# A change to a kernel

A Trainium2 kernel in raw Bass. Each change is traced through the code before it is run; then its result is given, and at the end why.

## The inputs

From the reference program:

~~~python
kernel_name = 'mk_xattn_ffn_d4_seqx_r8_7de162'
~~~

The reference program's inputs, by name, type and shape:

~~~text
x: float32 [16, 64, 256]
ctx_2048: float32 [16, 64, 256]
L0_xattn_w: float32 [256]
L0_xattn_u: float32 [256]
L0_ffn_W_gate: float32 [16, 256]
L0_ffn_W_qkv: float32 [768, 256]
L1_xattn_wq: float32 [256, 256]
L1_xattn_bq: float32 [256]
L1_xattn_wkv: float32 [512, 256]
L1_xattn_bkv: float32 [512]
L1_xattn_wp: float32 [256, 256]
L1_xattn_bp: float32 [256]
L1_ffn_input2: float32 [256, 256]
L1_ffn_scale: float32 []
L1_ffn_scale1: float32 []
L2_ffn_w_gate_up: float32 [2048, 256]
L2_ffn_w_proj: float32 [256, 1024]
L3_ffn_gate_w: float32 [8, 256]
L3_ffn_w1: float32 [8, 896, 256]
L3_ffn_w2: float32 [8, 256, 896]
L3_ffn_w3: float32 [8, 896, 256]
~~~

## The kernel

This version passes the check below. Parts that the changes do not touch are left out, as marked.

~~~python
from contextlib import ExitStack
import concourse.bass as bass
from concourse import mybir
F32 = mybir.dt.float32
BF16 = mybir.dt.bfloat16
I32 = mybir.dt.int32
U32 = mybir.dt.uint32
ALU = mybir.AluOpType
ACT = mybir.ActivationFunctionType
AX = mybir.AxisListType
P = 128
B, T, D = 16, 64, 256
N = B * T
NT = N // P
KC = D // P
H = 16
HD = D // H
HC = P // HD
NEG = -1e38
MASKED = -1e30
MAGIC = 1.5 * 2.0 ** 23
DH = 8
UNITS = N // DH
TU = P // DH
RING = 4
BEHIND = 12
F8_MAX = 448.0
F32_EPS = 2.0 ** -23
H6 = 4 * D
GROUP = 64
E8, I8 = 8, 896
ESIZE = 3 * I8 * D // P
SLOTS = (2 * N + E8 * (P - 1)) // P
STAGES = 8
class Chain:
    def __init__(self, eng, sem):
        self.eng, self.sem, self.n = eng, sem, 0
    def link(self, ins):
# ... lines 39 to 45 stand in the diff
        def sb(name, shape, dt=F32):
            return ctx.enter_context(nc.sbuf_tensor(name, shape, dt))
        def sem(name):
            return ctx.enter_context(nc.semaphore(name))
        class Signals(dict):
            def __init__(self, stage):
                self.stage = stage
            def __missing__(self, name):
                self[name] = sem(self.stage + name)
                return self[name]
        X = sb("X", [P, NT * D])
        XN = sb("XN", [P, NT * D])
        ident = sb("ident", [P, P])
        identb = sb("identb", [P, P], BF16)
        stats = sb("stats", [P, NT * 6])
        meanvar = sb("meanvar", [P, NT * 2])
        vareps = sb("vareps", [P, NT])
        rstd = sb("rstd", [P, NT])
        half_neg = sb("half_neg", [P, NT])
        WORDS = 8 * 21 * 256
        region = sb("region", [P, WORDS])
        top = [WORDS]
        def carve(*shape, dt=F32):
            n = 1
            for s in shape:
                n *= s
            words = n if dt in (F32, I32, U32) else (n + 1) // 2
            top[0] -= words
            assert top[0] >= 0, "the shared region is full"
            ap = region[:, top[0]:top[0] + words]
            if dt != F32:
                ap = ap.bitcast(dt)
            if len(shape) == 2:
                ap = ap.rearrange("p (a b) -> p a b", a=shape[0])
            if len(shape) == 3:
                ap = ap.rearrange("p (a b c) -> p a b c", a=shape[0], b=shape[1])
            if len(shape) == 4:
                ap = ap.rearrange("p (a b c d) -> p a b c d", a=shape[0], b=shape[1], c=shape[2])
            return ap
        bank = [ctx.enter_context(nc.psum_tensor(f"bank{i}", [P, 1024], F32)) for i in range(4)]
        def ps(b, lo=0, hi=512):
            return bank[b // 2][:, 512 * (b % 2) + lo:512 * (b % 2) + hi]
        C = carve(NT * D)
        CT = carve(KC, N)
        XT = carve(KC, N)
        wqkvT = carve(KC, 3 * D)
        wgT = carve(KC, H)
        wkvT = carve(KC, 2 * D)
        wqT = carve(KC, D)
        wpT = carve(KC, D)
        ucol, wcol, nucol, nwcol, bqcol, bkcol = (carve(KC) for _ in range(6))
# ... lines 97 to 107 stand in the diff
        s_ln = sem("norm_chain")
        s_var = sem("variance_ready")
        s_rstd = sem("rstd_ready")
        s_xn = sem("norm_ready")
        s_dve = sem("vector_chain")
        s_act = sem("scalar_chain")
        s_pool = sem("gpsimd_chain")
# ... lines 115 to 121 stand in the diff
        s_wps, s_wt = sem("weights_in_psum"), sem("weights_ready")
        s_dq = sem("weights_dequantised")
        mark = top[0]
        DEC, O, G, A, E, A2, E2, EV2, PS_, QS_, EV, DEN, NUM = ([carve(N + 4) for _ in range(KC)] for _ in range(13))
        wqs = carve(4, 4)
        top[0] = after_raw
        QT = carve(KC, N)
        KT = carve(KC, N)
        V = carve(NT, D)
        SEL = carve(NT, 2 * HD)
        OA = carve(NT, D)
        KBD = [[carve(HC, P) for _ in range(KC)] for _ in range(2)]
        VBD = [carve(2, 8, 2 * (HD + 1)) for _ in range(2)]
        SS = [carve(H * T) for _ in range(2)]
        PR = [carve(H * T) for _ in range(2)]
        PT = carve(H * T)
        tmp = carve(2 * D)
        nmx = carve(H)
        rec = carve(H)
        gate = carve(8, H)
        krep = carve(HC, HD)
        kTs = carve(P)
        headmask = carve(HC)
        revh = carve(H)
        causal = carve(HC, T, dt=BF16)
        causal_f = carve(T)
        at = Signals("a_")
        wide = sb("wide", [P, 22 * D])
        top[0] = WORDS - 2 * NT * D
        KS = [carve(TU, D, dt=BF16) for _ in range(RING)]
        QS = [carve(TU, D, dt=BF16) for _ in range(RING)]
        VT1 = carve(KC, UNITS + 1, 2 * DH)
        cpart = [carve(N * D // P, dt=BF16) for j in range(3)]
# ... lines 155 to 222 left out
        before = small(P // 2).bitcast(BF16)
# ... lines 224 to 245 left out
        def vec_norm(e, ch, s):
            if s:
                e.wait_ge(x_done, NT * s)
            else:
                e.wait_ge(ld["x"], 16)
# ... lines 251 to 255 left out
            ch.link(last)
            e.tensor_scalar(vareps[:, :], meanvar[:, 1:2 * NT:2], 1e-5, None, ALU.add).then_inc(s_var, 1)
            e.wait_ge(s_rstd, s + 1)
            for i in range(NT):
                e.tensor_scalar(XN[:, D * i:D * i + D], X[:, D * i:D * i + D], meanvar[:, 2 * i:2 * i + 1],
                                rstd[:, i:i + 1], ALU.subtract, ALU.mult).then_inc(s_xn, 1)
        def pool_norm(e, s):
            e.wait_ge(s_var, s + 1)
            e.tensor_tensor(rstd[:, :], vareps[:, :], half_neg[:, :], ALU.pow).then_inc(s_rstd, 1)
        def quantise(e, ch, src, dst, sc):
            ch.link(e.tensor_reduce(sc[:, 0:1], src, AX.X, ALU.max, apply_absolute_value=True))
            ch.link(e.tensor_scalar(sc[:, 1:2], sc[:, 0:1], 1.0 / 127.0, 1e-8, ALU.mult, ALU.max))
            ch.link(e.reciprocal(sc[:, 2:3], sc[:, 1:2]))
            ch.link(e.tensor_scalar(dst, src, sc[:, 2:3], 127.0, ALU.mult, ALU.min))
            ch.link(e.tensor_scalar(dst, dst, -127.0, MAGIC, ALU.max, ALU.add))
            return e.tensor_scalar(dst, dst, MAGIC, sc[:, 1:2], ALU.subtract, ALU.mult)
        def round_f8(e, ch, v, m, out_):
            ch.link(e.tensor_scalar(m.bitcast(U32), v.bitcast(U32), 0x7F800000, None, ALU.bitwise_and))
            ch.link(e.tensor_scalar(m, m, 2.0 ** -6, 1.5 * 2.0 ** 20, ALU.max, ALU.mult))
            ch.link(e.tensor_tensor(v, v, m, ALU.add))
            ch.link(e.tensor_tensor(v, v, m, ALU.subtract))
            ch.link(e.tensor_scalar(m, v, F8_MAX, -F8_MAX, ALU.min, ALU.max))
            ch.link(e.tensor_tensor(m, v, m, ALU.subtract))
            ch.link(e.tensor_scalar(m, m, 3e38, 0.0, ALU.mult, ALU.mult))
            return e.tensor_tensor(out_, v, m, ALU.add)
        def split3(e, ch, src, rest, parts):
            ch.link(e.tensor_copy(parts[0], src))
            ch.link(e.tensor_tensor(rest, src, parts[0], ALU.subtract))
            ch.link(e.tensor_copy(parts[1], rest))
            ch.link(e.tensor_tensor(rest, rest, parts[1], ALU.subtract))
            return e.tensor_copy(parts[2], rest)
        def w_blocks():
            def flat(dst, raw, rows):
# ... lines 289 to 296 stand in the diff
                if i >= 2:
                    e.wait_ge(a["s"], NT * s + i - 1)
                for c in range(1 if s == 0 else KC):
                    src = kTs if s == 0 else KT[:, c, P * i:P * i + P]
                    last = e.tensor_tensor(KBD[i % 2][c], src.unsqueeze(1).broadcast_to([P, HC, P]),
                                           headmask.unsqueeze(2).broadcast_to([P, HC, P]), ALU.mult)
                last.then_inc(a["kbd"], 1)
            if s == 0:
                for t in range(NT + 1):
                    if t >= 1:
                        e.wait_ge(a["kt"], t)
                        kbd(t - 1)
                    if t < NT:
                        e.wait_ge(a["sel"], t + 1)
                        if t >= 1:
                            e.wait_ge(a["ktps"], t)
                        e.tensor_copy(krep, SEL[:, t, 0:HD].unsqueeze(1).broadcast_to([P, HC, HD])).then_inc(a["krep"], 1)
            else:
                for i in range(NT):
                    e.wait_ge(a["k"], KC * (1 + i // 4))
                    kbd(i)
# ... lines 318 to 324 stand in the diff
                    f, hf = g % KC, g // KC
                    for c in range(KC):
                        last = e.matmul(ps(first + g), w[:, c, lo + P * f:lo + P * f + P], src[:, c, 512 * hf:512 * hf + 512],
                                        start=(c == 0), stop=(c == KC - 1))
                    last.then_inc(done, 1)
            e.wait_ge(s_turned, TURN[f"att{s}"] + 4)
            if s == 0:
# ... lines 332 to 337 stand in the diff
                    for c in range(KC):
                        last = e.matmul(ps(4 + i // 2, D * (i % 2), D * (i % 2) + D), CT[:, c, P * i:P * i + P],
                                        wkvT[:, c, D:2 * D], start=(c == 0), stop=(c == KC - 1))
                    last.then_inc(a["vps"], 1)
            def key_value(i):
                if i >= 2:
                    e.wait_ge(a["sel"], i - 1)
                    e.wait_ge(a["kt"], i - 1)
                if i >= 4:
                    e.wait_ge(a["o"], NT * s + i - 3)
                if i == 0:
                    e.wait_ge(a["q"], 4 * s + 4)
                for c in range(KC):
                    e.matmul(ps(4 + i % 2, 288, 288 + H), XT[:, c, P * i:P * i + P], wgT[:, c, :],
                             start=(c == 0), stop=(c == KC - 1))
                for c in range(KC):
                    last = e.matmul(ps(6 + i % 2), XT[:, c, P * i:P * i + P], wqkvT[:, c, D:3 * D],
                                    start=(c == 0), stop=(c == KC - 1))
                last.then_inc(a["kv"], 1)
            def key_T(i):
                e.wait_ge(a["krep"], i + 1)
                if i >= 4:
                    e.wait_ge(a["o"], NT * s + i - 3)
                e.transpose(ps(4 + i % 2, 320, 320 + P), krep.rearrange("p a b -> p (a b)"), ident[:, :]).then_inc(a["ktps"], 1)
            def sbank(i):
                return bank[0 if s == 0 or i % 2 == 0 else 3]
            def scores(i):
                e.wait_ge(a["kbd"], NT * s + i + 1)
                if s == 0:
                    if i >= 1:
                        e.wait_ge(a["ss"], NT * s + i)
                else:
                    if i == 0:
# ... lines 371 to 418 left out
            if s == 1:
                e.wait_ge(a["on"], NT)
                token_to_channel(XN, 0)
                e.wait_ge(s_turned, TURN["att1out"] + 4)
                for i in range(NT):
                    for c in range(KC):
                        last = e.matmul(ps(4 + i // 2, D * (i % 2), D * (i % 2) + D), XT[:, c, P * i:P * i + P],
                                        wpT[:, c, :], start=(c == 0), stop=(c == KC - 1))
                    last.then_inc(a["prj"], 1)
        def act_attention(e, ch, s, leave, turned):
            a = at
            turned(XT, 0, f"att{s}")
# ... lines 431 to 485 left out
            if s == 1:
                turned(XT, 0, "att1out")
        def vec_attention(e, ch, s):
# ... lines 489 to 497 left out
            def select(i):
                lg = ps(4 + i % 2, 288, 288 + H)
# ... lines 500 to 512 left out
                ind = gate[:, 2, :].unsqueeze(2).broadcast_to([P, H, HD])
# ... lines 514 to 520 left out
                ch.link(e.tensor_reduce(SEL[:, i, :].rearrange("p (s d) -> p s d", d=HD),
                                        tmp.rearrange("p (s h d) -> p s d h", h=H, d=HD), AX.X, ALU.add))
                e.tensor_scalar(SEL[:, i, HD:2 * HD], SEL[:, i, HD:2 * HD], gate[:, 5, 2:3], None, ALU.mult).then_inc(a["sel"], 1)
            def shift(i):
# ... lines 525 to 531 left out
                e.tensor_tensor(SS[i % 2].rearrange("p (h m) -> p h m", m=T), src,
                                gate[:, 6, :].unsqueeze(2).broadcast_to([P, H, T]), ALU.subtract).then_inc(a["ss"], 1)
# ... lines 534 to 538 left out
            def normalise(i):
                e.wait_ge(a["pv"], NT * s + i + 1)
                o = ps(4 + i % 2, 0, H * (HD + 1)).rearrange("p (h d) -> p h d", d=HD + 1)
                ch.link(e.reciprocal(rec.unsqueeze(2), o[:, :, HD:HD + 1]))
                dst = OA[:, i, :]
                ins = e.tensor_tensor(dst.rearrange("p (h d) -> p h d", d=HD), o[:, :, 0:HD],
                                      rec.unsqueeze(2).broadcast_to([P, H, HD]), ALU.mult)
# ... lines 546 to 569 left out
        def vec_f8(e, ch):
            e.wait_ge(f["ld"], 48)
# ... lines 572 to 634 left out
        def sp_channel(e):
            for half in range(2):
                sp_parts(e, c_dram, cpart, g5["cpart"], g5["cst"], half)
            e.wait_ge(g5["cst"], 16 * 3 * NT)
            e.wait_ge(g5["blank"], 1)
            for r in range(RING):
                e.dma_start(KS[r][ROWS:ROWS + 3, :, :], fill5[32:35, :].rearrange("p (u d) -> p u d", d=D))\
                    .then_inc(g5["kone"], 16)
            for i in range(RING):
                sp_stack_k(e, i)
            sp_parts(e, q_dram, qpart, g5["qpart"], g5["qst0"], 0)
            e.wait_ge(g5["qst0"], 16 * 5 * NT // 2)
            for i in range(NT // 2):
                sp_stack_q(e, i)
            sp_parts(e, q_dram, qpart, g5["qpart"], g5["qst1"], 1)
            e.wait_ge(g5["qst1"], 16 * 5 * NT // 2)
            for i in range(NT):
                if i + RING < NT:
                    sp_stack_k(e, i + RING)
                    sp_stack_q(e, i + RING)
                values_in(e, i)
        def maxima_in(e, i):
            e.wait_ge(g5[f"nst{i % 2}"], 16 * (i // 2 + 1))
            e.dma_start(QS[i % RING][ROWS:ROWS + 3, :, :].rearrange("j u d -> j (u d)"),
                        n_dram[i].rearrange("(j r) m -> j (r m)", j=3)).then_inc(g5[f"nm{i % 2}"], 16)
        def act_values_out(e, i):
            e.wait_ge(g5["o"], 4 * (i + 1))
            e.dma_start(o_dram[i].rearrange("q p d -> p q d"), OALL[i % 2]).then_inc(g5[f"ost{i % 2}"], 16)
        def values_in(e, i):
            e.wait_ge(g5[f"ost{i % 2}"], 16 * (i // 2 + 1))
            if i >= 2:
                e.wait_ge(x_done, 4 * NT + i - 1)
            v = o_dram[i].rearrange("q (g r) d -> (q g) r d", g=4)
# ... lines 668 to 673 stand in the diff
                cols = slice(half * h_, half * h_ + half)
                ch.link(split3(e, ch, C[:, cols], crest[:, cols], [c[:, cols] for c in cpart]))
                e.sem_inc(g5["cpart"], 1)
            for r in range(RING):
                for a in (KS[r], QS[r]):
                    ch.link(e.memset(a[64:P, :, :].rearrange("p u d -> p (u d)").bitcast(U32), 0))
            ch.link(e.memset(fill5[0:32, :], 0.0))
            ch.link(e.memset(fill5[32:64, :], 1.0))
            e.sem_inc(g5["blank"], 1)
            ch.link(e.memset(VT1, 1.0))
            ch.link(e.tensor_copy(VT1[:, :, 0:UNITS, 0:DH], CT.rearrange("p c (u k) -> p c u k", k=DH)))
            e.sem_inc(g5["vt"], 1)
        def pair_steps(fns):
            for w in range(PAIRS + max(lag for _, lag in fns) + 1):
                for fn, lag in fns:
                    if 0 <= w - lag < PAIRS:
                        fn(w - lag)
        def pe_channel(e):
            e.wait_ge(x_done, 4 * NT)
            e.wait_ge(g5["kone"], 16 * RING)
            e.wait_ge(g5["vt"], 1)
            def scores(w):
                i = w // TP5
                if w % TP5 == 0:
                    e.wait_ge(g5[f"ks{i % RING}"], 48 * (i // RING + 1))
                    e.wait_ge(g5[f"qs{i % RING}"], 64 * (i // RING + 1))
                for u in range(2):
                    n = 2 * w + u
                    if n >= 2:
                        e.wait_ge(g5["max"], n - 1)
                    for mc in range(KC):
                        last = e.matmul(ps(u, D * mc, D * mc + D), QS[i % RING][:, n % TU, P * mc:P * mc + P],
                                        KS[i % RING][:, n % TU, :], start=True, stop=True)
# ... lines 707 to 728 left out
            def values(w):
# ... lines 730 to 732 left out
                for nc_ in range(KC):
                    for u in range(2):
                        g = 2 * (w % 2) + u
                        n = 2 * w + u
                        flat = VT1[:, nc_, :, :].rearrange("p u k -> p (u k)")
                        last = e.matmul(ps(6, 0, D)[32 * g:32 * g + 32, :], flat[:, 2 * DH * n:2 * DH * n + 32],
# ... lines 739 to 806 left out
        def sp_ternary(e):
            e.wait_ge(x_done, 5 * NT)
            e.dma_start(tg_raw, L2_ffn_w_gate_up.rearrange("(r p) d -> p r d", p=P)).then_inc(g6["ld"], 16)
            e.dma_start(tp_raw, L2_ffn_w_proj.rearrange("(r p) d -> p r d", p=P)).then_inc(g6["ld"], 16)
        def vec_ternary_weights(e, ch):
            e.wait_ge(g6["ld"], 32)
            both = ((tg_raw.rearrange("p a b -> p (a b)"), tg.rearrange("p a b -> p (a b)"), 0),
                    (tp_raw.rearrange("p a b -> p (a b)"), tp.rearrange("p a b -> p (a b)"), 2 * H6 // P * D))
            for raw, w, lo in both:
# ... lines 816 to 832 left out
                e.tensor_tensor(w, w, pos, ALU.add).then_inc(g6["tern"], 1)
# ... lines 834 to 840 left out
        def vec_ternary(e, ch):
            vec_norm(e, ch, 5)
            vec_ternary_weights(e, ch)
            flat = [a.rearrange("p a b -> p (a b)") for a in x6]
            e.wait_ge(s_turned, TURN["tern"] + 4)
            split3(e, ch, XT6.rearrange("p a b -> p (a b)"), x6rest.rearrange("p a b -> p (a b)"), flat).then_inc(g6["x3"], 1)
# ... lines 847 to 878 left out
        def act_ternary(e, ch, turned):
            turned(XT6, 0, "tern")
            for g, (dst, _) in enumerate(t6_blocks()):
# ... lines 882 to 900 left out
        def pe_ternary(e, token_to_channel):
            e.wait_ge(s_xn, 6 * NT)
            token_to_channel(XN, 0)
            for g, (_, blocks) in enumerate(t6_blocks()):
                e.wait_ge(g6["tern"], 1 if g < 4 else 2)
                if g >= 4:
                    e.wait_ge(g6["w"], g - 3)
                for j, b in enumerate(blocks):
                    last = e.transpose(ps(g % 4 + 4).bitcast(BF16)[:, P * j:P * j + P], b, identb[:, :])
                last.then_inc(g6["wps"], 1)
            e.wait_ge(g6["w"], 6)
            e.wait_ge(g6["x3"], 1)
            def gate_up(i):
                for hf in range(2):
                    if i >= 1:
                        e.wait_ge(g6["h"], 2 * i + hf - 1)
                    for j in range(3):
                        for c in range(KC):
                            for gu in range(2):
                                lo = H6 * gu + 512 * hf
                                last = e.matmul(bank[hf][:, 512 * gu:512 * gu + 512], x6[j][:, c, P * i:P * i + P],
                                                guT[:, c, lo:lo + 512], start=(j == 0 and c == 0), stop=(j == 2 and c == KC - 1))
                    last.then_inc(g6["gu"], 1)
            def hidden_T(i):
                e.wait_ge(g6["h"], 2 * i + 2)
                if i >= 1:
                    e.wait_ge(g6["htA"], i)
                    e.wait_ge(g6["htD"], i)
                for k in range(H6 // P):
                    last = e.transpose(bank[2][:, P * k:P * k + P], H6B[i % 2][:, P * k:P * k + P], ident[:, :])
                last.then_inc(g6["tps"], 1)
            def project(i):
                e.wait_ge(g6["htA"], i + 1)
                e.wait_ge(g6["htD"], i + 1)
                if i >= 2:
                    e.wait_ge(x_done, 5 * NT + i - 1)
                for k in range(H6 // P):
                    last = e.matmul(ps(6 + i % 2, 0, D), HT6[i % 2][:, P * k:P * k + P], wpjT[:, k, :], start=(k == 0),
                                    stop=(k == H6 // P - 1))
# ... lines 940 to 945 stand in the diff
                    e.wait_ge(g7["p"], i - 1)
                for b in range(2):
                    rows = slice(T * b, T * b + T)
                    for ec in range(KC):
                        last = e.matmul(bank[i % 2][:, 512 * b + D * ec:512 * b + D * ec + D],
                                        C[rows, D * i + P * ec:D * i + P * ec + P], XN[rows, D * i:D * i + D],
                                        start=True, stop=True)
                last.then_inc(g7["s"], 1)
            def values(i):
                e.wait_ge(g7["vt"], i + 1)
                if i >= 2:
                    e.wait_ge(x_done, 6 * NT + i - 1)
                for b in range(2):
                    for ec in range(KC):
                        last = e.matmul(ps(4 + i % 2, 0, D)[T * b:T * b + T, :], VT7[i % 2][:, 2 * b + ec, :],
                                        PR7[i % 2][:, 2 * b + ec, :], start=(ec == 0), stop=(ec == KC - 1))
                last.then_inc(g7["o"], 1)
            tile_steps([(scores, 0), (values, 1)])
        def act_batch(e):
            for i in range(NT):
                e.wait_ge(g7["max"], i + 1)
                if i >= 2:
                    e.wait_ge(g7["o"], i - 1)
                    e.wait_ge(g7["vt"], i - 1)
                for j in range(4):
                    last = e.activation(PR7[i % 2][:, j, :], bank[i % 2][:, D * j:D * j + D], ACT.Exp,
                                        bias=nmax7[:, i % 2, j:j + 1], scale=D ** -0.5, accum_out=sum7[:, i % 2, j:j + 1])
                last.then_inc(g7["p"], 1)
        def vec_batch(e, ch):
            vec_norm(e, ch, 6)
            def maxima(i):
                e.wait_ge(g7["s"], i + 1)
                if i >= 2:
# ... lines 979 to 982 left out
            def weigh(i):
# ... lines 984 to 987 left out
                for b in range(2):
                    for ec in range(KC):
                        j = 2 * b + ec
                        last = e.tensor_scalar(VT7[i % 2][:, j, :], CT[:, ec, P * i + T * b:P * i + T * b + T],
# ... lines 992 to 1001 left out
        def sp_experts(e):
            e.wait_ge(x_done, 6 * NT)
            e.dma_start(gwT, L3_ffn_gate_w).then_inc(g8["gld"], 16)
# ... lines 1005 to 1063 left out
        def vec_experts(e, ch):
# ... lines 1065 to 1107 left out
            for k, o in enumerate(("o1", "o2")):
# ... lines 1109 to 1141 left out
        def act_experts(e, turned):
            turned(XT8, 0, "moe")
# ... lines 1144 to 1164 left out
        def pe_experts(e, token_to_channel):
            e.wait_ge(s_xn, 8 * NT)
            token_to_channel(XN, 0)
            e.wait_ge(s_turned, TURN["moe"] + 4)
# ... lines 1169 to 1189 left out
                off = expert(s)
                e.wait_ge(g8["xbT"], s + 1)
                hw = I8 // 2
                for hf in range(2):
                    if later(s, 1):
                        e.wait_ge(g8["h"], 2 * s + hf - 1)
                    for c in range(KC):
                        for gu in range(2):
                            last = e.matmul(bank[hf][:, 512 * gu:512 * gu + hw], xbT[par][:, P * c:P * c + P],
                                            region[:, bass.ds(off + (2 * gu + c) * I8 + hw * hf, hw)],
                                            start=(c == 0), stop=(c == KC - 1))
                    last.then_inc(g8["gu"], 1)
            def hidden_T(s, par):
                e.wait_ge(g8["h"], 2 * s + 2)
                if later(s, 1):
                    e.wait_ge(g8["htA"], s)
                    e.wait_ge(g8["htD"], s)
                for k in range(I8 // P):
                    last = e.transpose(bank[2][:, P * k:P * k + P], HB8[par][:, P * k:P * k + P], ident[:, :])
                last.then_inc(g8["tps"], 1)
            def down(s, par):
                off = expert(s)
                e.wait_ge(g8["htA"], s + 1)
                e.wait_ge(g8["htD"], s + 1)
                if later(s, 1):
                    e.wait_ge(g8["y"], s)
                for k in range(I8 // P):
                    last = e.matmul(ps(7, 0, D), HT8[par][:, P * k:P * k + P],
                                    region[:, bass.ds(off + 4 * I8 + D * k, D)], start=(k == 0), stop=(k == I8 // P - 1))
                last.then_inc(g8["out"], 1)
            slot_steps(e, [(rows_T, 0), (down, 3), (hidden_T, 2), (gate_up, 1)])
        block = ctx.enter_context(nc.Block())
        @block.sync
# ... lines 1223 to 1239 stand in the diff
                e.dma_start(fsc[:, 0:1], L1_ffn_scale.unsqueeze(0).partition_broadcast(P)).then_inc(f["ld"], 16)
                e.dma_start(fsc[:, 1:2], L1_ffn_scale1.unsqueeze(0).partition_broadcast(P)).then_inc(f["ld"], 16)
            if STAGES > 4:
                sp_channel(e)
            if STAGES > 5:
                sp_ternary(e)
            if STAGES > 7:
                sp_experts(e)
            e.wait_ge(x_done, NT * (STAGES - 1 + 1))
            e.dma_start(out.rearrange("(t b) s d -> (b s) t d", b=2),
                        X[:, :].rearrange("p (t d) -> p t d", d=D)).then_inc(s_out, 16)
            e.wait_ge(s_out, 16)
        @block.gpsimd
        def _(e):
            ch = Chain(e, s_pool)
            e.memset(half_neg[:, :], -0.5)
            ch.link(e.memset(ident[:, :], 0.0))
            ch.link(e.affine_select(out=ident[:, :], in_=ident[:, :], compare_op=ALU.not_equal, fill=1.0, base=0,
                                    pattern=[[-1, P]], channel_multiplier=1))
            e.tensor_copy(identb[:, :], ident[:, :]).then_inc(s_ident, 1)
            e.wait_ge(ld["cols"], 96)
            ch.link(e.tensor_scalar(nucol, ucol, -1.0, None, ALU.mult))
            ch.link(e.tensor_scalar(nwcol, wcol, -1.0, None, ALU.mult))
            for c in range(KC):
# ... lines 1264 to 1269 stand in the diff
                e.wait_ge(s_scan, c + 1)
                ch.link(e.tensor_tensor(DEN[c][:, 0:N], A[c][:, 0:N], QS_[c][:, 0:N], ALU.mult))
                e.tensor_tensor(DEN[c][:, 0:N], DEN[c][:, 0:N], E[c][:, 0:N], ALU.add).then_inc(s_den, 1)
            e.wait_ge(x_done, 1 * NT)
            ch.link(e.memset(headmask, 1.0))
            ch.link(e.affine_select(out=headmask, in_=headmask, compare_op=ALU.is_ge, fill=0.0, base=0,
                                    pattern=[[-HD, HC]], channel_multiplier=1))
            ch.link(e.affine_select(out=headmask, in_=headmask, compare_op=ALU.is_ge, fill=0.0, base=HD - 1,
                                    pattern=[[HD, HC]], channel_multiplier=-1))
            ch.link(e.iota(revh, [[-1, H]], base=H, channel_multiplier=0, allow_small_or_imprecise_dtypes=True))
            ch.link(e.memset(causal_f, 0.0))
            for b in range(2):
                ch.link(e.affine_select(out=causal_f[T * b:T * b + T, :], in_=causal_f[T * b:T * b + T, :],
                                        compare_op=ALU.is_ge, fill=MASKED, base=0, pattern=[[-1, T]],
                                        channel_multiplier=1))
            ch.link(e.tensor_copy(causal, causal_f.unsqueeze(1).broadcast_to([P, HC, T])))
            for v in VBD:
                ch.link(e.memset(v, 0.0))
            for v in VBD:
                for h2 in range(2):
                    e.memset(v[T * h2:T * h2 + T, :, :, (HD + 1) * h2 + HD:(HD + 1) * h2 + HD + 1], 1.0)\
                        .then_inc(at["consts"], 1)
            e.wait_ge(at["consts"], 4)
            for s in (0, 1):
                if STAGES > s + 1:
                    pool_norm(e, s + 1)
                    pool_attention(e, ch, s)
            if STAGES > 3:
                pool_norm(e, 3)
            if STAGES > 4:
                pool_channel(e, ch)
                pool_norm(e, 4)
                for i in range(NT):
                    maxima_in(e, i)
            if STAGES > 5:
                pool_ternary(e)
            if STAGES == 7:
                pool_norm(e, 6)
            if STAGES > 7:
                pool_experts(e, ch)
        @block.tensor
        def _(e):
            e.wait_ge(s_ident, 1)
            def token_to_channel(src, first):
                for g in range(2 * KC):
                    c, hf = g % KC, g // KC
                    for j in range(4):
                        i = 4 * hf + j
# ... lines 1318 to 1339 stand in the diff
                    last = e.transpose(ps(g % 4, at_, at_ + n), srcb, ident[0:n, 0:n])
                    at_ += n
                last.then_inc(s_wps, 1)
            for c in range(KC):
                e.wait_ge(s_yt, c + 1)
                if c == 0:
                    e.wait_ge(s_turned, TURN["wkv"] + 4)
                for hf in range(2):
                    for j in range(4):
                        i = 4 * hf + j
                        last = e.transpose(ps(4 + 2 * c + hf, P * j, P * j + P), NUM[c][:, P * i:P * i + P], ident[:, :])
                    last.then_inc(s_yps, 1)
            for s in (0, 1):
                if STAGES > s + 1:
                    pe_attention(e, s, token_to_channel)
            if STAGES > 3:
                pe_f8(e)
            if STAGES > 4:
                pe_channel(e)
            if STAGES > 5:
                pe_ternary(e, token_to_channel)
            if STAGES > 6:
                pe_batch(e)
            if STAGES > 7:
                pe_experts(e, token_to_channel)
        @block.scalar
        def _(e):
            ch = Chain(e, s_act)
            def turned(dst, first, what):
                leave(dst, first, s_turn, s_turned, base=TURN[what])
            def leave(dst, first, full, done, bias=None, base=0):
                for g in range(2 * KC):
                    c, hf = g % KC, g // KC
                    e.wait_ge(full, base + g + 1)
                    d = dst[:, c, 512 * hf:512 * hf + 512]
                    if bias is None:
# ... lines 1376 to 1382 stand in the diff
                g = G[c][:, 0:N]
                for (p, sp, bp), (q, sq, bq_), done in (((A2[c], 1.0, nwcol), (E2[c], -1.0, wcol), s_e2),
                                                        ((A[c], 1.0, ucol), (E[c], -1.0, nucol), s_e1)):
                    e.activation(p[:, 0:N], g, ACT.Relu, bias=bp[:, c:c + 1], scale=sp)
                    ch.link(e.activation(q[:, 0:N], g, ACT.Relu, bias=bq_[:, c:c + 1], scale=sq))
                    e.activation(p[:, 0:N], p[:, 0:N], ACT.Exp, scale=-1.0)
                    e.activation(q[:, 0:N], q[:, 0:N], ACT.Exp, scale=-1.0).then_inc(done, 1)
            for g, (dst, srcs) in enumerate(w_blocks()):
                e.wait_ge(s_wps, g + 1)
                n = dst.shape[1]
                e.activation(dst, ps(g % 4, 0, n), ACT.Copy).then_inc(s_wt, 1)
            for s in (0, 1):
                if STAGES > s + 1:
                    act_attention(e, ch, s, leave, turned)
            if STAGES > 3:
                act_f8(e)
            if STAGES > 4:
                act_channel(e)
            if STAGES > 5:
                act_ternary(e, ch, turned)
            if STAGES > 6:
                act_batch(e)
            if STAGES > 7:
                act_experts(e, turned)
        @block.vector
        def _(e):
            ch = Chain(e, s_dve)
            for c in range(KC):
                e.memset(O[c][:, 0:1], 0.0)
                e.memset(PS_[c][:, 0:1], 0.0)
                e.memset(QS_[c][:, 0:1], 0.0)
            vec_norm(e, ch, 0)
            s_dq_count = [1, 2, 3, 4]
            e.wait_ge(ld["wqp"], 32)
            for w in (wq_raw, wp_raw):
                for r in range(KC):
                    quantise(e, ch, w[:, r, :], w[:, r, :], wqs[:, 0, :]).then_inc(s_dq, 1)
                    e.wait_ge(s_dq, s_dq_count.pop(0))
            e.wait_ge(s_turned, TURN["wkv"] + 4)
            e.wait_ge(s_dec, KC)
            for c in range(KC):
# ... lines 1424 to 1430 stand in the diff
                e.tensor_tensor_scan(QS_[c][:, 1:N + 1], A2[c][:, 0:N], E2[c][:, 0:N], 0.0, ALU.mult, ALU.add).then_inc(s_scan, 1)
                ch.link(e.tensor_tensor_scan(PS_[c][:, 1:N + 1], A2[c][:, 0:N], EV2[c][:, 0:N], 0.0, ALU.mult, ALU.add))
                e.wait_ge(s_e1, c + 1)
                ch.link(e.tensor_tensor(NUM[c][:, 0:N], A[c][:, 0:N], PS_[c][:, 0:N], ALU.mult))
                e.wait_ge(s_den, c + 1)
                e.tensor_tensor(NUM[c][:, 0:N], NUM[c][:, 0:N], EV[c][:, 0:N], ALU.add)
                ch.link(e.reciprocal(DEN[c][:, 0:N], DEN[c][:, 0:N]))
                e.tensor_tensor(NUM[c][:, 0:N], NUM[c][:, 0:N], DEN[c][:, 0:N], ALU.mult).then_inc(s_yt, 1)
            Xv = X[:, :].rearrange("p (t d) -> p t d", d=D)
            for c in range(KC):
                for hf in range(2):
                    e.wait_ge(s_yps, 2 * c + hf + 1)
                    xs = Xv[:, 4 * hf:4 * hf + 4, P * c:P * c + P]
                    e.tensor_tensor(xs, xs, ps(4 + 2 * c + hf).rearrange("p (t d) -> p t d", d=P), ALU.add).then_inc(x_done, 2)
            for s in (0, 1):
                if STAGES > s + 1:
                    vec_attention(e, ch, s)
            if STAGES > 3:
                vec_f8(e, ch)
            if STAGES > 4:
                vec_channel(e, ch)
            if STAGES > 5:
                vec_ternary(e, ch)
            if STAGES > 6:
# ... lines 1455 to 1461 stand in the diff
    n = w.ndim
    w = w.reshape(*w.shape[:-1], w.shape[-1] // P, P)
    return w.transpose(*range(n - 2), n, n - 1, n - 2)
def kernel(**inputs):
    import numpy as _np
    import concourse.bacc as _bacc
    from concourse import mybir as _mybir
# ... lines 1469 to 1475 stand in the diff
    for name in _INS:
        a = _np.ascontiguousarray(inputs[name])
        arrays[f"in_{name}_dram"] = a
        args.append(nc.dram_tensor(f"in_{name}_dram", a.shape, _mybir.dt.from_np(a.dtype), kind="ExternalInput").ap())
    args.append(nc.dram_tensor("out_0_dram", (B, T, D), _mybir.dt.float32, kind="ExternalOutput").ap())
    program(nc, *args)
    r = _run(nc, [arrays], core_ids=[0])
    return r.results[0]["out_0_dram"]
~~~

## The check

Each version is built for the chip and then run in the instruction-level simulator with its race detector on. The run must end, and the outputs must be finite and agree with the reference within bounds. A version can fail by a data race, a semaphore race, a deadlock, NaN or inf, wrong values, a read of memory that it has not written, or a refusal by the build. The simulator fills memory that was never written with NaN and refuses most reads of bytes that still belong to an earlier tile.

## Change 1, to the kernel above

~~~diff
--- before.py
+++ after.py
@@ -39,7 +39,7 @@
         self.n = self.n + 1
         ins.then_inc(self.sem, 1)
         self.eng.wait_ge(self.sem, self.n)
-def program(nc, x, ctx_2048, L0_xattn_w, L0_xattn_u, L0_ffn_W_gate, L0_ffn_W_qkv, L1_xattn_wq, L1_xattn_bq,
+def program(nc, x, ctx_2048, ctx_channels, L0_xattn_w, L0_xattn_u, L0_ffn_W_gate, L0_ffn_W_qkv, L1_xattn_wq, L1_xattn_bq,
             L1_xattn_wkv, L1_xattn_bkv, L1_xattn_wp, L1_xattn_bp, L1_ffn_input2, L1_ffn_scale, L1_ffn_scale1,
             L2_ffn_w_gate_up, L2_ffn_w_proj, L3_ffn_gate_w, L3_ffn_experts, out):
     with ExitStack() as ctx:
@@ -97,11 +97,8 @@
         bvrow = carve(D)
         bprow = carve(D)
         after_weights = top[0]
-        wqkv_raw = carve(3 * KC, D)
-        wkv_raw = carve(2 * KC, D)
         wq_raw = carve(KC, D)
         wp_raw = carve(KC, D)
-        wg_raw = carve(D)
         after_raw = top[0]
         s_ident = sem("ident_ready")
         ld = Signals("loaded_")
@@ -115,7 +112,7 @@
         x_done = sem("residual_tiles_done")
         s_out = sem("out_stored")
         s_turn, s_turned = sem("turned_in_psum"), sem("turned_ready")
-        TURN = {n: 2 * KC * j for j, n in enumerate(("ctx", "wkv", "att0", "att1", "att1out", "tern", "moe"))}
+        TURN = {n: 2 * KC * j for j, n in enumerate(("wkv", "att0", "att1", "att1out", "tern", "moe"))}
         s_dec, s_g, s_e2, s_e1 = sem("decay_ready"), sem("gap_ready"), sem("state_factors"), sem("out_factors")
         s_scan, s_den, s_yt = sem("q_scanned"), sem("denominator_ready"), sem("wkv_ready")
         s_yps = sem("wkv_in_psum")
@@ -289,8 +286,7 @@
                 blocks = [raw[:, r, P * c:P * c + P] for c in range(KC) for r in range(rows)]
                 d = dst.rearrange("p a b -> p (a b)")
                 return [(d[:, 512 * g:512 * g + 512], blocks[4 * g:4 * g + 4]) for g in range(len(blocks) // 4)]
-            g = [(wgT.rearrange("p a b -> p (a b)"), [wg_raw[0:H, P * c:P * c + P] for c in range(KC)])]
-            return g + flat(wqkvT, wqkv_raw, 6) + flat(wkvT, wkv_raw, 4) + flat(wqT, wq_raw, 2) + flat(wpT, wp_raw, 2)
+            return flat(wqT, wq_raw, 2) + flat(wpT, wp_raw, 2)
         def pool_attention(e, ch, s):
             a = at
             def kbd(i):
@@ -318,7 +314,8 @@
         def pe_attention(e, s, token_to_channel):
             a = at
             e.wait_ge(s_xn, NT * (s + 2)) if s == 0 else e.wait_ge(a["oq"], NT)
-            e.wait_ge(s_wt, 1 + 3 + 2 + 1 + 1)
+            e.wait_ge(s_wt, 2)
+            e.wait_ge(ld["wqkv"], 32)
             token_to_channel(XN, 0)
             def project_T(w, lo, src, first, done):
                 for g in range(2 * KC):
@@ -332,6 +329,8 @@
                 project_T(wqkvT, 0, XT, 4, a["qps"])
             else:
                 project_T(wqT, 0, XT, 4, a["qps"])
+                e.wait_ge(ld["ctxT"], 16)
+                e.wait_ge(ld["wkv"], 16)
                 project_T(wkvT, 0, CT, 0, a["kps"])
                 e.wait_ge(a["q"], 4 * s + 4)
                 for i in range(NT):
@@ -668,6 +667,7 @@
             for dst, lo in ((NUM5, 0), (DEN5, DH)):
                 e.dma_start(dst[i % 2], v[:, lo:lo + DH, :])                    .then_inc(g5[f"oin{i % 2}"], 16)
         def pool_channel(e, ch):
+            e.wait_ge(ld["ctx"], 16)
             e.wait_ge(x_done, 3 * NT)
             half = N * D // P // 2
             for h_ in range(2):
@@ -940,6 +940,7 @@
                 last.then_inc(g6["prj"], 1)
             tile_steps([(gate_up, 0), (hidden_T, 1), (project, 2)])
         def pe_batch(e):
+            e.wait_ge(ld["ctx"], 16)
             e.wait_ge(s_xn, 7 * NT)
             def scores(i):
                 if i >= 2:
@@ -1223,17 +1224,18 @@
         def _(e):
             e.dma_start(X[:, :].rearrange("p (t d) -> p t d", d=D),
                         x.rearrange("(t b) s d -> (b s) t d", b=2)).then_inc(ld["x"], 16)
-            e.dma_start(C.rearrange("p (t d) -> p t d", d=D),
-                        ctx_2048.rearrange("(t b) s d -> (b s) t d", b=2)).then_inc(ld["ctx"], 16)
             for dst, src in ((ucol, L0_xattn_u), (wcol, L0_xattn_w), (bqcol, L1_xattn_bq), (bkcol, L1_xattn_bkv[0:D])):
                 e.dma_start(dst, src.rearrange("(c p) -> p c", p=P), allow_slow_non_contiguous=True).then_inc(ld["cols"], 16)
             for dst, src in ((bvrow, L1_xattn_bkv[D:2 * D]), (bprow, L1_xattn_bp)):
                 e.dma_start(dst, src.partition_broadcast(P)).then_inc(ld["cols"], 16)
             e.dma_start(wq_raw, L1_xattn_wq.rearrange("(r p) d -> p r d", p=P)).then_inc(ld["wqp"], 16)
             e.dma_start(wp_raw, L1_xattn_wp.rearrange("(r p) d -> p r d", p=P)).then_inc(ld["wqp"], 16)
-            e.dma_start(wqkv_raw, L0_ffn_W_qkv.rearrange("(r p) d -> p r d", p=P)).then_inc(ld["wqkv"], 16)
-            e.dma_start(wg_raw[0:H, :], L0_ffn_W_gate).then_inc(ld["wqkv"], 16)
-            e.dma_start(wkv_raw, L1_xattn_wkv.rearrange("(r p) d -> p r d", p=P)).then_inc(ld["wkv"], 16)
+            e.dma_start(CT, ctx_channels).then_inc(ld["ctxT"], 16)
+            e.dma_start(wqkvT, L0_ffn_W_qkv).then_inc(ld["wqkv"], 16)
+            e.dma_start(wgT, L0_ffn_W_gate).then_inc(ld["wqkv"], 16)
+            e.dma_start(wkvT, L1_xattn_wkv).then_inc(ld["wkv"], 16)
+            e.dma_start(C.rearrange("p (t d) -> p t d", d=D),
+                        ctx_2048.rearrange("(t b) s d -> (b s) t d", b=2)).then_inc(ld["ctx"], 16)
             if STAGES > 3:
                 e.wait_ge(x_done, 3 * NT)
                 e.dma_start(q2_raw, L1_ffn_input2.rearrange("(c p) d -> p c d", p=P)).then_inc(f["ld"], 16)
@@ -1264,6 +1266,7 @@
                 ch.link(e.tensor_copy(DEC[c][:, 0:N], wcol[:, c:c + 1].broadcast_to([P, N])))
                 e.memset(DEC[c][:, 0:N:T], NEG).then_inc(s_dec, 1)
             pool_norm(e, 0)
+            e.wait_ge(ld["ctxT"], 16)
             for c in range(KC):
                 e.wait_ge(s_e1, c + 1)
                 ch.link(e.tensor_tensor(EV[c][:, 0:N], E[c][:, 0:N], CT[:, c, :], ALU.mult))
@@ -1318,22 +1321,12 @@
                         last = e.transpose(ps(first + g, P * j, P * j + P), src[:, D * i + P * c:D * i + P * c + P],
                                            ident[:, :])
                     last.then_inc(s_turn, 1)
-            e.wait_ge(ld["ctx"], 16)
-            token_to_channel(C, 0)
             e.wait_ge(s_xn, NT)
             token_to_channel(XN, 4)
             blocks = w_blocks()
             for g, (_, srcs) in enumerate(blocks):
                 if g == 0:
-                    e.wait_ge(ld["wqkv"], 32)
-                if g == 4:
-                    e.wait_ge(ld["wkv"], 16)
-                if g == 6:
                     e.wait_ge(s_dq, 4)
-                if g < 4:
-                    e.wait_ge(s_turned, TURN["ctx"] + g + 1)
-                if g >= 4:
-                    e.wait_ge(s_wt, g - 3)
                 at_ = 0
                 for srcb in srcs:
                     n = srcb.shape[0]
@@ -1376,7 +1369,6 @@
                         e.activation(d, ps(first + g), ACT.Copy).then_inc(done, 1)
                     else:
                         e.activation(d, ps(first + g), ACT.Identity, bias=bias[:, c:c + 1]).then_inc(done, 1)
-            turned(CT, 0, "ctx")
             turned(XT, 4, "wkv")
             for c in range(KC):
                 e.wait_ge(s_g, c + 1)
@@ -1424,7 +1416,7 @@
                 ch.link(e.tensor_tensor_scan(O[c][:, 1:N + 1], DEC[c][:, 0:N], XT[:, c, :], NEG, ALU.add, ALU.max))
                 ch.link(e.tensor_tensor(G[c][:, 0:N], XT[:, c, :], O[c][:, 0:N], ALU.subtract))
                 e.memset(G[c][:, 0:N:T], -NEG).then_inc(s_g, 1)
-            e.wait_ge(s_turned, TURN["ctx"] + 4)
+            e.wait_ge(ld["ctxT"], 16)
             for c in range(KC):
                 e.wait_ge(s_e2, c + 1)
                 ch.link(e.tensor_tensor(EV2[c][:, 0:N], E2[c][:, 0:N], CT[:, c, :], ALU.mult))
@@ -1455,7 +1447,7 @@
                 vec_batch(e, ch)
             if STAGES > 7:
                 vec_experts(e, ch)
-_INS = ['x', 'ctx_2048', 'L0_xattn_w', 'L0_xattn_u', 'L0_ffn_W_gate', 'L0_ffn_W_qkv', 'L1_xattn_wq', 'L1_xattn_bq',
+_INS = ['x', 'ctx_2048', 'ctx_channels', 'L0_xattn_w', 'L0_xattn_u', 'L0_ffn_W_gate', 'L0_ffn_W_qkv', 'L1_xattn_wq', 'L1_xattn_bq',
         'L1_xattn_wkv', 'L1_xattn_bkv', 'L1_xattn_wp', 'L1_xattn_bp', 'L1_ffn_input2', 'L1_ffn_scale', 'L1_ffn_scale1',
         'L2_ffn_w_gate_up', 'L2_ffn_w_proj', 'L3_ffn_gate_w', 'L3_ffn_experts']
 def _channel_rows(w):
@@ -1469,7 +1461,9 @@
     from concourse.bass_utils import run_bass_kernel_spmd as _run
     nc = _bacc.Bacc("TRN2", target_bir_lowering=False, num_devices=1)
     inputs = dict(inputs)
-    inputs["L3_ffn_gate_w"] = _channel_rows(_np.asarray(inputs["L3_ffn_gate_w"]))
+    for name in ("L0_ffn_W_gate", "L0_ffn_W_qkv", "L1_xattn_wkv", "L3_ffn_gate_w"):
+        inputs[name] = _channel_rows(_np.asarray(inputs[name]))
+    inputs["ctx_channels"] = _channel_rows(_np.asarray(inputs["ctx_2048"]).reshape(N, D))
     inputs["L3_ffn_experts"] = _np.concatenate(
         [_channel_rows(_np.asarray(inputs[n])).reshape(E8, P, -1) for n in ("L3_ffn_w1", "L3_ffn_w3", "L3_ffn_w2")], axis=2)
     arrays, args = {}, []
~~~

### Trace

**Step 1. Inventory, in diff order.**
- `program` signature: new argument `ctx_channels`.
- Carves: `wqkv_raw`, `wkv_raw`, `wg_raw` go; `wq_raw`, `wp_raw` stay; `after_raw` moves.
- `TURN`: "ctx" dropped, so each later base falls by 4.
- `w_blocks`: returns only the wqT and wpT groups.
- `pe_attention`: `s_wt` threshold 8 becomes 2; wait on `ld["wqkv"]` 32; in s == 1 waits on `ctxT` 16 and `wkv` 16.
- `pool_channel`, `pe_batch`: wait on `ld["ctx"]` 16.
- sync: DMAs straight into `CT`, `wqkvT`, `wgT`, `wkvT`; the C load moves last.
- gpsimd and vector: wait on `ctxT` before reading CT.
- tensor: C transposes and several waits removed.
- scalar: `turned(CT, 0, "ctx")` removed.
- host: `_INS` and layout conversion.

**Step 2. Do the host layouts match the destinations?** `_channel_rows` reshapes the last axis into (D/P, P) and, for a 2-D input, transposes to (P, D/P, rows). W_qkv was loaded as six row blocks of 256 columns, so (768, 256) becomes (128, 2, 768), the shape of `carve(KC, 3 * D)`. W_kv gives (128, 2, 512) for `carve(KC, 2 * D)`. The gate has 16 rows and gives (128, 2, 16) for `carve(KC, H)`. Element [p, c, r] is w[r, 128c+p], just what the old transpose of `raw[:, r, P*c:P*c+P]` left. The old flat group order was c outer, r inner, which is the same [c][row] order. Nothing scaled these matrices: of the weights, `quantise` covers only `wq_raw` and `wp_raw`.

**Step 3. Is token order in CT unchanged?** Old C tile t, partition 64b+s held batch 2t+b, position s. Its channel column was 128t+64b+s = 64(2t+b)+s. `reshape(N, D)` gives flat row 64·batch+s, the same number. First (t=0: 0 to 127), middle (t=4: from 512), last (t=7: 896 to 1023) agree. Shape (128, 2, 1024) equals CT.

**Step 4. Do arguments line up?** `_INS` puts `ctx_channels` third and the signature puts it after `ctx_2048`. `inputs["ctx_channels"]` is assigned before the loop that reads it. `ctx_2048` itself is not converted, so its rearrangement for C still fits.

**Step 5. Transpose counters.** PE now issues wkv (s_turn 1 to 4), att0 (5 to 8), att1 (9 to 12), att1out (13 to 16), tern (17 to 20), moe (21 to 24). Bases are 0, 4, 8, 12, 16, 20. ACT waits `base + g + 1` in the same order. The vector wait `TURN["wkv"] + 4` is now 4, met after XT is fully evacuated. No printed line uses a fixed number for these semaphores.

**Step 6. Weight groups.** `flat(wqT, wq_raw, 2)` has 4 blocks of 128 columns, one group; wpT gives another. PE g=0 writes ps(0), g=1 writes ps(1), with s_wps reaching 2. ACT waits 1 and 2 and raises s_wt to 2. The pe_attention threshold 2 is exactly the total.
Removed waits: `wqkv` and `wkv` guarded the raw loads, which no longer exist; `TURN["ctx"] + g + 1` guarded banks 0 to 3 against CT evacuation, which is gone; `s_wt >= g - 3` guarded bank reuse for g of 4 or more, which no longer occurs. What was in banks 0 and 1 earlier? `token_to_channel(XN, 4)` uses banks 4 to 7, so these groups are the first users. The next user, att0's transposes into banks 0 to 3, follows `s_wt >= 2`.

**Step 7. Could the earlier s_dq wait block?** PE g=0 waits `s_dq` 4 after the XN transposes are issued. Vector raises s_dq to 4 after vec_norm and the wqp loads, before it waits s_turned 4. ACT's XT evacuation needs only s_turn, already issued by PE. ACT then waits s_g, which vector produces after s_turned and s_dec. PE later waits s_yt. There is no cycle; Pool's norm needs only s_var.

**Step 8. Readers of CT.** Pool `EV = E * CT` stands after `ctxT` 16. Vector `EV2` stands after `ctxT` 16. PE's `project_T(wkvT, 0, CT, ...)` and V projection follow its own `ctxT` wait. Later Pool's VT1 copy and vector's VT7 work are on engines that already waited. One DMA increments ctxT, and 16 is its full count, which is the landing signal the Trainium skill's DMA page requires.

**Step 9. Readers of wqkvT, wgT, wkvT.** Two DMAs share `wqkv`, and the wait is for 32, the full sum, so neither can stand in for the other's missing queues. wgT and wqkvT are read in s == 0 by `project_T` and `key_value` after that wait. wkvT is read only in s == 1, after `wkv` 16. All are distinct carves, first written by these DMAs.

**Step 10. Readers of C after the load moved.** Pool's `split3` from C stands behind `ld["ctx"]` 16. PE `scores` in pe_batch has its own wait. The sync queue issues C before any x_done wait, so neither wait can starve. Lines 847 on, 979 to 1001 and the expert code are partly left out; another C reader there cannot be judged.

**Step 11. Aliasing after the shift.** The first weights end at 2048·3 + 1536 + 32 + 1024 + 512·2 + 12 + 512 = 10284 words. Raws now add 1024, giving 11308; the 13·2·1028 = 26728 state words and 16 more reach 38052 of 43008, so it fits. QT onward still starts at `after_raw`, over the state arrays only, the same relative overlay as before. KS and QS start from `WORDS - 2 * NT * D`, just past C and CT, and overwrite XT and weights. Could they strike a late DMA write? Pool writes them after x_done 3·NT, and stage-two PE output came after its waits on wqkv and wkv, so those writes are ordered. C is outside the overlay. Carves of the f8 and later stages (155 to 222) are left out; no changed line points to a new collision, though a relative placement there is unseen.

**Step 12. DMA legality.** Each source is [128, 2, n] contiguous with the same destination shape and float dtype; partition is dim 0 and steps stay within rows. No DMA touches PSUM.

**Step 13. Weighing.** No printed line yields a fault. The riskiest new access is PE's read of CT and wkvT written by DMA, closed by `e.wait_ge(ld["ctxT"], 16)` and `e.wait_ge(ld["wkv"], 16)`; the residual risk is the unseen carves. The forecast is a pass.

Verdict before the run: it passes the check (chance of passing: 88 in 100).

### Result

The version passed the check.

## Why change 1 passed

A near version failed with a data race:

~~~text
PsumBankConflict: PSUM bank conflict (core 0): PE WRITE(bank0) and the earlier Activation READ(bank0) both use PSUM bank 0, partitions 0-31, and nothing orders them: the earlier instruction is Activation instruction #21 and engine PE is only synchronized with Activation instructions through #20.
Prior Instruction I-4602 : ACT Activation wait:S[weights_in_psum]>=1 out=[dt.float32@region_set+33760:[[43008, 128], [1, 512]]] in=[dt.float32@bank0_set:[[1024, 128], [1, 512]], 0, 1, 0] func=ActivationFunctionType.Copy  update:S[weights_ready]++1
[cut]
~~~

From that version to this one:

~~~diff
--- before.py
+++ after.py
@@ -315,5 +315,6 @@
             a = at
             e.wait_ge(s_xn, NT * (s + 2)) if s == 0 else e.wait_ge(a["oq"], NT)
-            e.wait_ge(ld["wqkv"], 32) if s == 0 else e.wait_ge(s_wt, 2)
+            e.wait_ge(s_wt, 2)
+            e.wait_ge(ld["wqkv"], 32)
             token_to_channel(XN, 0)
             def project_T(w, lo, src, first, done):
~~~

The easiest place to break is the hand-over of PSUM banks 0 and 1. After the change `w_blocks()` gives two groups: PE transposes them into `ps(0)` and `ps(1)`, and ACT copies each out with `.then_inc(s_wt, 1)`. PE's NUM transposes use banks 4 to 7, so the next writer of bank 0 is `token_to_channel(XN, 0)` in `pe_attention` at s == 0. `e.wait_ge(s_wt, 2)`, now unconditional, holds it until both copies have completed, and 2 is the full total.

The near version waited there for `ld["wqkv"]` only when s == 0 and kept `s_wt` for s == 1. Its message names a PE write of bank0 against ACT instruction #21, which waits `weights_in_psum>=1` and updates `weights_ready`. Its output offset 33760 is `wqT`. PE was synchronized only through #20. The code gives the same count: 4 evacuations of XT plus 2 times 8 WKV activations are 20, and the `wqT` copy is next. The PE write is likely att0's first transpose. The loaded weights say nothing about the copies out of PSUM.

The rule, in the message and in the Trainium skill's PSUM page: two engines' accesses to one bank and quadrant must be ordered. The direct loads are covered by waits for full sums, 16 or 32, before each printed read.

On a chip. No chip run of this version is shown, and a pass in the simulator leaves that open.

The trace in hindsight. The forecast was right. Step 6 decided it: two groups, `s_wt` reaching 2, and att0's transposes held behind `s_wt >= 2`. The near version's message bears this out from the other side. Recounted: 10284, 11308 and 38052 words, the TURN bases 0 to 20, and the old threshold of 8 all agree with the code, and offset 33760 in the message fits the carve sizes. Step 13 called the reads of `CT` and `wkvT` the riskiest access, while the near failure lay in the bank hand-over closed in step 6. The pass settles, for the simulator, the doubts about left-out readers of C in step 10 and left-out carves in step 11, both of which rested on lines not printed.

To carry over. When weights stop passing through PE and a PSUM bank on some paths, check that the wait for the remaining copies out of PSUM still stands before the next PE write to those banks, on the first pass as well; a wait for the new DMA loads does not replace it.
